# A change to a kernel

A Trainium2 kernel in raw Bass. Each change is traced through the code before it is run; then its result is given, and at the end why.

## The inputs

The reference program's inputs, by name, type and shape:

~~~text
x: float32 [64, 128, 512]
cond_1024: float32 [64, 512]
L0_cond_Wz: float32 [1024, 512]
L0_cond_bz: float32 [512]
L0_cond_Wr: float32 [1024, 512]
L0_cond_br: float32 [512]
L0_cond_Wh: float32 [1024, 512]
L0_cond_bh: float32 [512]
L0_cond_Wp: float32 [512, 512]
L0_cond_bp: float32 [512]
~~~

## The kernel

This version passes the check below. Lines that stand in the diff are not repeated here, as marked.

~~~python
from contextlib import ExitStack
import concourse.bass as bass
from concourse import mybir
ALU = mybir.AluOpType
ACT = mybir.ActivationFunctionType
F32 = mybir.dt.float32
F32R = mybir.dt.float32r
F16 = mybir.dt.float16
U32 = mybir.dt.uint32
AX_X = mybir.AxisListType.X
# ... lines 11 to 23 stand in the diff
    D = wr.shape[0] - H
    assert D == H == KC * P
    T = BLOCKS * BLOCK
# ... lines 27 to 34 stand in the diff
             C: wh[D:, :].rearrange(rows, p=P), PROP: wp.rearrange(rows, p=P)}
    with ExitStack() as ctx:
        def sb(name, shape, dt=F32):
# ... lines 38 to 57 stand in the diff
        h_prop = sb("h_prop", [P, KC, B])
        h_split = sb("h_split", [P, KC, 2, B], F16)
        q_split = sb("q_split", [P, KC, 2, B], F16)
        p_split = q_split
        gate = [sb(f"gate{g}", [P, KC, B]) for g in range(4)]
# ... lines 63 to 89 stand in the diff
        x_hi_ready, x_lo_ready = sem("x_hi_ready"), sem("x_lo_ready")
        x_group_summed, x_group_out = sem("x_group_summed"), sem("x_group_out")
# ... lines 92 to 98 stand in the diff
        h_hi_ready, h_lo_ready = sem("h_hi_ready"), sem("h_lo_ready")
        p_hi_ready, p_lo_ready = sem("p_hi_ready"), sem("p_lo_ready")
        out_ready = sem("out_ready")
        def propagates(t):
            return t % CHUNK == CHUNK - 1 and t < T - 1
# ... lines 104 to 110 stand in the diff
            def load_x(m):
                sp.dma_start(x_blk[m % RING][:], x[m]).then_inc(x_loaded[m % RING], 16)
            def load_rec(g):
# ... lines 114 to 131 stand in the diff
                if m + RING < BLOCKS:
                    sp.wait_ge(stored[m % RING], 16 * (m // RING + 1))
                    load_x(m + RING)
            for n in range(RING):
                sp.wait_ge(stored[n], 16 * len(range(n, BLOCKS, RING)))
# ... lines 137 to 286 stand in the diff
                dve.wait_ge(h_prop_ready, n + 1)
                nc.vector.tensor_copy(h_split[:, half, 0, :], h_prop[:, half, :]).then_inc(h_hi_ready, 1)
            for n, half in enumerate(HALVES):
# ... lines 290 to 309 stand in the diff
                m, s = divmod(t, BLOCK)
                props = props_before(t)
                h_in = h_prop if t % CHUNK == 0 else h_even_odd[(t - 1) % 2]
                h_out = h_even_odd[t % 2]
                for n, half in enumerate(HALVES):
                    dve.wait_ge(gate_ready[R], 2 * t + n + 1)
                    nc.vector.tensor_tensor(q_split[:, half, 0, :], gate[R][:, half, :], h_in[:, half, :], ALU.mult).then_inc(q_hi_ready, 1)
                for half in HALVES:
                    nc.vector.tensor_tensor(q_full[:, half, :], gate[R][:, half, :], h_in[:, half, :], ALU.mult).then_inc(q_full_ready, 1)
                for n, half in enumerate(HALVES):
                    dve.wait_ge(q_hi_ready, 2 * t + n + 1)
                    dve.wait_ge(q_full_ready, 2 * t + n + 1)
                    subtract_hi(q_full, q_split, half).then_inc(q_lo_ready, 1)
                dve.wait_ge(gate_ready[Z], t + 1)
                nc.vector.scalar_tensor_tensor(out=keep[:], in0=gate[Z][:], scalar=-1.0, in1=h_in[:], op0=ALU.add,
                                               op1=ALU.mult).then_inc(keep_ready, 1)
                for n, half in enumerate(HALVES):
                    dve.wait_ge(gate_ready[C], 2 * t + n + 1)
                    nc.vector.scalar_tensor_tensor(out=new[:, half, :], in0=gate[C][:, half, :], scalar=h_scale,
                                                   in1=gate[Z][:, half, :], op0=ALU.mult, op1=ALU.mult).then_inc(new_ready, 1)
                dve.wait_ge(keep_ready, t + 1)
                prop = propagates(t)
                split = p_split if prop else h_split
                hi, lo, count = (p_hi_ready, p_lo_ready, 2 * props) if prop else (h_hi_ready, h_lo_ready, 2 * t + 2)
                for n, half in enumerate(HALVES):
                    dve.wait_ge(new_ready, 2 * t + n + 1)
                    nc.vector.tensor_tensor(split[:, half, 0, :], new[:, half, :], keep[:, half, :], ALU.subtract).then_inc(hi, 1)
                for half in HALVES:
                    nc.vector.tensor_tensor(h_out[:, half, :], new[:, half, :], keep[:, half, :], ALU.subtract).then_inc(h_new_ready, 1)
                for n, half in enumerate(HALVES):
                    dve.wait_ge(hi, count + n + 1)
                    dve.wait_ge(h_new_ready, 2 * t + n + 1)
# ... lines 342 to 349 stand in the diff
                        nc.vector.tensor_scalar(h_split[:, half, 0, :], gate[PROP][:, half, :], h_scale, None,
                                                ALU.mult).then_inc(h_hi_ready, 1)
                    for half in HALVES:
                        nc.vector.tensor_scalar(h_prop[:, half, :], gate[PROP][:, half, :], h_scale, None,
                                                ALU.mult).then_inc(h_prop_ready, 1)
                    for n, half in enumerate(HALVES):
                        dve.wait_ge(h_hi_ready, 2 * t + n + 3)
                        dve.wait_ge(h_prop_ready, 2 * props + n + 3)
# ... lines 358 to 374 stand in the diff
                        pe.wait_ge(x_hi_ready, k + 1)
                        pe.wait_ge(x_lo_ready, k + 1)
                    pe.wait_ge(win_hi_ready[g], k + 1)
                    pe.wait_ge(win_lo_ready[g], k + 1)
                    for j in range(KC):
# ... lines 380 to 414 stand in the diff
                        mm = nc.tensor.matmul(acc[g][:, j, :], weights[g][:, k, j * P:(j + 1) * P], values[:, k, lo, :],
                                              start=False, stop=False, skip_group_check=True)
                return mm
            LOW, HIGH = range(KC)[HALVES[0]], range(KC)[HALVES[1]]
            for g in range(GATES):
                pe.wait_ge(wrec_hi_ready[g], 1)
# ... lines 421 to 430 stand in the diff
                rec(R, wrec_hi, h_split, LOW, 0)
                pe.wait_ge(h_hi_ready, 2 * t + 2)
                rec(R, wrec_lo, h_split, HIGH, 0)
                rec(R, wrec_hi, h_split, HIGH, 0)
                pe.wait_ge(h_lo_ready, 2 * t + 1)
                rec(R, wrec_hi, h_split, LOW, 1)
                pe.wait_ge(seed_ready[Z], t + 1)
                rec(Z, wrec_lo, h_split, LOW, 0)
                pe.wait_ge(h_lo_ready, 2 * t + 2)
                rec(R, wrec_hi, h_split, HIGH, 1).then_inc(product_done[R], 1)
                rec(Z, wrec_hi, h_split, LOW, 0)
# ... lines 442 to 447 stand in the diff
                rec(C, wrec_hi, q_split, LOW, 0)
# ... lines 449 to 466 stand in the diff
                    rec(PROP, wrec_hi, p_split, LOW, 0)
                    pe.wait_ge(p_hi_ready, 2 * props + 2)
                    rec(PROP, wrec_lo, p_split, HIGH, 0)
                    rec(PROP, wrec_hi, p_split, HIGH, 0)
                    pe.wait_ge(p_lo_ready, 2 * props + 1)
# ... lines 472 to 481 stand in the diff
    from concourse.bass_utils import run_bass_kernel_spmd
    B, T, D = x.shape
    kc, blocks = D // P, T // BLOCK
    x = np.asarray(x)
    x_laid = x.reshape(B, blocks, BLOCK, kc, P).transpose(1, 4, 3, 2, 0)
    h0_laid = np.asarray(cond_1024).reshape(B, kc, P).transpose(2, 1, 0)
    biases = np.stack([np.asarray(b).reshape(kc, P).T for b in (L0_cond_br, L0_cond_bz, L0_cond_bh, L0_cond_bp)], axis=1)
    given = {"x": x_laid, "h0": h0_laid, "wz": L0_cond_Wz, "wr": L0_cond_Wr, "wh": L0_cond_Wh, "wp": L0_cond_Wp, "biases": biases}
    arrays = {f"{n}_dram": np.ascontiguousarray(np.asarray(a)) for n, a in given.items()}
    nc = bacc.Bacc("TRN2", target_bir_lowering=False, num_devices=1)
    args = [nc.dram_tensor(n, a.shape, mybir.dt.from_np(a.dtype), kind="ExternalInput").ap() for n, a in arrays.items()]
    out = nc.dram_tensor("out_dram", x_laid.shape, F32, kind="ExternalOutput").ap()
    gru_kernel(nc, *args, out)
    result = run_bass_kernel_spmd(nc, [arrays], core_ids=[0])
    got = result.results[0]["out_dram"]
    return np.ascontiguousarray(got.transpose(4, 0, 3, 2, 1)).reshape(B, T, D)
~~~

## The check

Each version is built for the chip and then run in the instruction-level simulator with its race detector on. The run must end, and the outputs must be finite and agree with the reference within bounds. A version can fail by a data race, a semaphore race, a deadlock, NaN or inf, wrong values, a read of memory that it has not written, or a refusal by the build. The simulator fills memory that was never written with NaN and refuses most reads of bytes that still belong to an earlier tile.

## Change 1, to the kernel above

~~~diff
--- before.py
+++ after.py
@@ -11,13 +11,16 @@
 P = 128
 CHUNK = 4
 BLOCK = 8
-RING = 3
+RING = 4
 R, Z, C, PROP = range(4)
 GATES = 3
 EXP_MASK = 0x7F800000
 TOP = 14
-TINY = 2.0**-40
-SPLIT_AT = {2: 0, 4: 1, 5: 2, 6: 3}
+FLOOR = 2.0**-47
+AHEAD = 2
+MAG_AT = {1: (0, 1), 2: (2, 3)}
+SCALE_AT = 4
+SPLIT_AT = {5: (0, 1), 6: (2, 3)}
 def gru_kernel(nc, x, h0, wz, wr, wh, wp, biases, out):
     BLOCKS, _, KC, _, B = x.shape
     H = wp.shape[0]
@@ -27,8 +30,33 @@
     N = BLOCK * B
     GROUPS = GATES * KC
     PER_GROUP = 3 * KC
-    FILL = GROUPS * PER_GROUP // BLOCK
+    PER_BLOCK = GROUPS * PER_GROUP
     BANKS = 4
+    LAST = BLOCKS - 1
+    HALF = BLOCK // 2
+    TAIL = 2 * PER_BLOCK // (BLOCK + HALF)
+    def group_of(n):
+        if n < GROUPS * LAST:
+            m, n = divmod(n, GROUPS)
+            steps = slice(0, BLOCK)
+        else:
+            half, n = divmod(n - GROUPS * LAST, GROUPS)
+            m, steps = LAST, slice(half * HALF, (half + 1) * HALF)
+        g, j = divmod(n, KC)
+        return m, g, j, steps
+    def groups_for(g, t):
+        m, s = divmod(t, BLOCK)
+        before = GROUPS * m + (GROUPS if m == LAST and s >= HALF else 0)
+        return before + KC * (g + 1)
+    def issued(t):
+        m, s = divmod(t, BLOCK)
+        if t >= BLOCK * (LAST - 1):
+            return PER_BLOCK * LAST + min(TAIL * (t + 1 - BLOCK * (LAST - 1)), 2 * PER_BLOCK)
+        first = PER_BLOCK + AHEAD * PER_GROUP if m == 0 else PER_BLOCK * (m + 1)
+        return first + (PER_BLOCK * (m + 2) - first) * (s + 1) // BLOCK
+    def fill_of(t):
+        first = issued(t - 1) if t else PER_BLOCK + AHEAD * PER_GROUP
+        return first, (first + issued(t)) // 2, issued(t)
     rows = "(k p) n -> p k n"
     w_in = {R: wr[0:D, :].rearrange(rows, p=P), Z: wz[0:D, :].rearrange(rows, p=P), C: wh[0:D, :].rearrange(rows, p=P)}
     w_rec = {R: wr[D:, :].rearrange(rows, p=P), Z: wz[D:, :].rearrange(rows, p=P),
@@ -38,20 +66,20 @@
             return ctx.enter_context(nc.sbuf_tensor(name, shape, dt))
         def sem(name):
             return ctx.enter_context(nc.semaphore(name))
-        win_hi = [sb(f"win_hi{g}", [P, KC, H], F32R) for g in range(GATES)]
-        win_lo = [sb(f"win_lo{g}", [P, KC, H], F32R) for g in range(GATES)]
+        win_hi = [sb(f"win_hi{g}", [P, KC, H], F16) for g in range(GATES)]
+        win_lo = [sb(f"win_lo{g}", [P, KC, H], F16) for g in range(GATES)]
         wrec_hi = [sb(f"wrec_hi{g}", [P, KC, H], F16) for g in range(4)]
         wrec_lo = [sb(f"wrec_lo{g}", [P, KC, H], F16) for g in range(4)]
         bias = sb("bias", [P, 4, KC])
         prop_bias = sb("prop_bias", [P, KC, B])
         x_blk = [sb(f"x_blk{n}", [P, KC, BLOCK, B]) for n in range(RING)]
-        x_hi = [sb(f"x_hi{n}", [P, KC, N], F32R) for n in range(2)]
-        x_lo = [sb(f"x_lo{n}", [P, KC, N], F32R) for n in range(2)]
+        x_hi = [sb(f"x_hi{n}", [P, KC, N], F16) for n in range(2)]
+        x_lo = [sb(f"x_lo{n}", [P, KC, N], F16) for n in range(2)]
         x_part = [sb(f"x_part{n}", [P, GATES, KC, BLOCK, B]) for n in range(2)]
         def stage_in(g):
             return x_part[0][:, g].rearrange("p j s b -> p (j s b)").rearrange("p (k n) -> p k n", k=KC)
         stage_rec = [x_part[1][:, g].rearrange("p j s b -> p (j s b)").rearrange("p (k n) -> p k n", k=KC) for g in range(GATES)]
-        stage_rec.append(x_blk[2][:].rearrange("p k s b -> p (k s b)").rearrange("p (k n) -> p k n", k=KC))
+        stage_rec.append(x_blk[RING - 1][:].rearrange("p k s b -> p (k s b)").rearrange("p (k n) -> p k n", k=KC))
         HALVES = [slice(0, KC // 2), slice(KC // 2, KC)]
         WHOLE = [slice(0, KC)]
         h_even_odd = [sb("h_even", [P, KC, B]), sb("h_odd", [P, KC, B])]
@@ -63,27 +91,41 @@
         q_full = sb("q_full", [P, KC, B])
         keep = sb("keep", [P, KC, B])
         new = sb("new", [P, KC, B])
-        ones = new
-        HS = 4
-        mag = sb("mag", [P, 5])
-        pow2 = sb("pow2", [P, 5])
-        inv_pow2 = sb("inv_pow2", [P, 5])
-        scale = sb("scale", [P, 5])
-        unscale = sb("unscale", [P, 5])
+        floor = keep
+        ones = sb("ones", [P, P])
+        HS, WIN, XM = 4, 5, 5 + GATES
+        mag = sb("mag", [P, XM])
+        mag_win = sb("mag_win", [P, KC])
+        mag_x = [sb(f"mag_x{n}", [P, KC]) for n in range(2)]
+        pow2 = sb("pow2", [P, XM])
+        inv_pow2 = sb("inv_pow2", [P, XM])
+        scale = sb("scale", [P, XM])
+        unscale = sb("unscale", [P, XM])
         seed_scale = sb("seed_scale", [P, 4])
+        x_pow2 = sb("x_pow2", [P, 2])
+        x_inv_pow2 = sb("x_inv_pow2", [P, 2])
+        x_scale = sb("x_scale", [P, 2])
+        part_unscale = sb("part_unscale", [P, 2, GATES])
+        warm = sb("warm", [P, 1])
         h_scale, h_unscale = scale[:, HS:HS + 1], unscale[:, HS:HS + 1]
         acc_bank = [ctx.enter_context(nc.psum_tensor(f"acc{g}", [P, 2, KC, B], F32)) for g in range(4)]
         acc = [bank[:, 0] for bank in acc_bank]
-        mag_sum = acc[PROP][:, 0, :]
+        def mag_sum(col):
+            bank = col if col < HS else col - WIN if WIN <= col < XM else PROP
+            return acc_bank[bank][:, 1, 0, col:col + 1]
         x_acc = [ctx.enter_context(nc.psum_tensor(f"x_acc{n}", [P, N], F32)) for n in range(BANKS)]
         h0_loaded, bias_loaded = sem("h0_loaded"), sem("bias_loaded")
         win_loaded = [[sem(f"win_loaded{g}_{k}") for k in range(KC)] for g in range(GATES)]
         wrec_loaded = [sem(f"wrec_loaded{g}") for g in range(4)]
         x_first_loaded = [sem(f"x_first_loaded{k}") for k in range(KC)]
         x_loaded, stored = [sem(f"x_loaded{n}") for n in range(RING)], [sem(f"stored{n}") for n in range(RING)]
-        mag_ready, mag_reduced = sem("mag_ready"), sem("mag_reduced")
-        scale_step, scale_ready, unscale_ready = sem("scale_step"), sem("scale_ready"), sem("unscale_ready")
-        seed_scale_ready, acc_opened = sem("seed_scale_ready"), sem("acc_opened")
+        floor_ready, acc_opened, warm_ready = sem("floor_ready"), sem("acc_opened"), sem("warm_ready")
+        mag_ready = [sem(f"mag_ready{g}") for g in range(XM)]
+        mag_reduced = [sem(f"mag_reduced{g}") for g in range(XM)]
+        mag_x_ready, mag_x_reduced = sem("mag_x_ready"), sem("mag_x_reduced")
+        pow2_ready, scale_ready, unscale_ready = ([sem(f"{what}_ready{g}") for g in range(XM)] for what in ("pow2", "scale", "unscale"))
+        x_pow2_ready, x_scale_ready, part_unscale_ready = sem("x_pow2_ready"), sem("x_scale_ready"), sem("part_unscale_ready")
+        seed_scale_ready = [sem(f"seed_scale_ready{g}") for g in range(4)]
         win_hi_ready, win_lo_ready = ([sem(f"win_{part}_ready{g}") for g in range(GATES)] for part in ("hi", "lo"))
         wrec_hi_ready, wrec_lo_ready = ([sem(f"wrec_{part}_ready{g}") for g in range(4)] for part in ("hi", "lo"))
         ones_ready, prop_bias_ready = sem("ones_ready"), sem("prop_bias_ready")
@@ -92,7 +134,7 @@
         seed_ready = [sem(f"seed_ready{g}") for g in range(4)]
         product_done = [sem(f"product_done{g}") for g in range(4)]
         gate_ready = [sem(f"gate_ready{g}") for g in range(4)]
-        GATE_COUNT = {R: 2, Z: 1, C: 2, PROP: 2}
+        PARTS = {R: 2, Z: 1, C: 2, PROP: 2}
         q_hi_ready, q_full_ready, q_lo_ready = sem("q_hi_ready"), sem("q_full_ready"), sem("q_lo_ready")
         keep_ready, new_ready = sem("keep_ready"), sem("new_ready")
         h_new_ready, h_prop_ready = sem("h_new_ready"), sem("h_prop_ready")
@@ -104,7 +146,7 @@
         def props_before(t):
             return t // CHUNK
         def x_loads(m):
-            return 16 * (m // RING + 1)
+            return 16 * (m // RING + (1 if m % RING else 0))
         block = ctx.enter_context(nc.Block())
         @block.sync
         def _(sp):
@@ -114,18 +156,20 @@
                 sp.dma_start(stage_rec[g], w_rec[g]).then_inc(wrec_loaded[g], 16)
             for k in range(KC):
                 sp.dma_start(x_blk[0][:, k], x[0, :, k]).then_inc(x_first_loaded[k], 16)
+            for k in range(KC):
                 sp.dma_start(stage_in(R)[:, k, :], w_in[R][:, k, :]).then_inc(win_loaded[R][k], 16)
-            sp.dma_start(h_prop[:], h0).then_inc(h0_loaded, 16)
             sp.dma_start(bias[:], biases).then_inc(bias_loaded, 16)
             for g in (Z, C):
                 for k in range(KC):
                     sp.dma_start(stage_in(g)[:, k, :], w_in[g][:, k, :]).then_inc(win_loaded[g][k], 16)
+            sp.dma_start(h_prop[:], h0).then_inc(h0_loaded, 16)
+            load_x(1)
             for g in range(4):
                 load_rec(g)
-            load_x(1)
+            load_x(2)
             sp.wait_ge(wrec_hi_ready[PROP], 1)
             sp.wait_ge(wrec_lo_ready[PROP], 1)
-            load_x(2)
+            load_x(3)
             for m in range(BLOCKS):
                 sp.wait_ge(out_ready, BLOCK * (m + 1))
                 sp.dma_start(out[m], x_blk[m % RING][:]).then_inc(stored[m % RING], 16)
@@ -137,150 +181,218 @@
         @block.scalar
         def _(act):
             def split_x(m, k):
-                if m:
-                    act.wait_ge(x_loaded[m % RING], x_loads(m) - (16 if m % RING == 0 else 0))
-                else:
-                    act.wait_ge(x_first_loaded[k], 16)
-                nc.scalar.copy(x_hi[m % 2][:, k, :], x_blk[m % RING][:, k].rearrange("p s b -> p (s b)")).then_inc(x_hi_ready, 1)
-            def copy_group(m, n):
-                act.wait_ge(x_group_summed, GROUPS * m + n + 1)
-                g, j = divmod(n, KC)
-                nc.scalar.activation(x_part[m % 2][:, g, j].rearrange("p s b -> p (s b)"), x_acc[n % BANKS][:],
-                                     ACT.Identity, bias=bias[:, g, j:j + 1]).then_inc(x_group_out, 1)
+                act.wait_ge(x_scale_ready, m + 1)
+                nc.scalar.activation(x_hi[m % 2][:, k, :], x_blk[m % RING][:, k].rearrange("p s b -> p (s b)"), ACT.Copy,
+                                     scale=x_scale[:, m % 2:m % 2 + 1]).then_inc(x_hi_ready, 1)
+            def copy_group(n):
+                m, g, j, steps = group_of(n)
+                act.wait_ge(x_group_summed, n + 1)
+                if m == 0:
+                    act.wait_ge(part_unscale_ready, g + 1)
+                elif j == 0:
+                    act.wait_ge(part_unscale_ready, GATES + m)
+                    if m == 1:
+                        act.wait_ge(wrec_lo_ready[g], 1)
+                cols = (steps.stop - steps.start) * B
+                nc.scalar.activation(x_part[m % 2][:, g, j, steps].rearrange("p s b -> p (s b)"), x_acc[n % BANKS][:, 0:cols],
+                                     ACT.Identity, bias=bias[:, g, j:j + 1],
+                                     scale=part_unscale[:, m % 2, g:g + 1]).then_inc(x_group_out, 1)
             def split_in(g, k):
-                act.wait_ge(win_loaded[g][k], 16)
-                nc.scalar.copy(win_hi[g][:, k, :], stage_in(g)[:, k, :]).then_inc(win_hi_ready[g], 1)
+                act.wait_ge(scale_ready[WIN + g], 1)
+                nc.scalar.activation(win_hi[g][:, k, :], stage_in(g)[:, k, :], ACT.Copy,
+                                     scale=scale[:, WIN + g:WIN + g + 1]).then_inc(win_hi_ready[g], 1)
             def split_rec(g):
-                act.wait_ge(scale_ready, g + 2)
+                act.wait_ge(scale_ready[g], 1)
                 nc.scalar.activation(wrec_hi[g][:], stage_rec[g], ACT.Copy, scale=scale[:, g:g + 1]).then_inc(wrec_hi_ready[g], 1)
             def squash(g, func, count, halves):
-                act.wait_ge(product_done[g], count)
+                act.wait_ge(product_done[g], count + 1)
                 for half in halves:
                     nc.scalar.activation(gate[g][:, half, :], acc[g][:, half, :], func, scale=unscale[:, g:g + 1]).then_inc(gate_ready[g], 1)
             def seed(g, t):
                 if t == 0:
-                    act.wait_ge(x_group_out, KC * (g + 1))
                     act.wait_ge(acc_opened, 1)
+                    act.wait_ge(seed_scale_ready[g], 1)
                 else:
-                    act.wait_ge(gate_ready[g], GATE_COUNT[g] * t)
-                    if t % BLOCK == 0:
-                        act.wait_ge(x_group_out, GROUPS * (t // BLOCK) + KC * (g + 1))
+                    act.wait_ge(gate_ready[g], PARTS[g] * t)
+                if t % BLOCK == 0 or t == T - HALF:
+                    act.wait_ge(x_group_out, groups_for(g, t))
                 added = x_part[t // BLOCK % 2][:, g, :, t % BLOCK, :]
                 nc.scalar.activation(acc[g], added, ACT.Copy, scale=seed_scale[:, g:g + 1]).then_inc(seed_ready[g], 1)
             def seed_prop(n):
                 if n:
-                    act.wait_ge(gate_ready[PROP], GATE_COUNT[PROP] * n)
+                    act.wait_ge(gate_ready[PROP], PARTS[PROP] * n)
+                else:
+                    act.wait_ge(acc_opened, 1)
+                    act.wait_ge(seed_scale_ready[PROP], 1)
+                    act.wait_ge(prop_bias_ready, KC)
                 nc.scalar.activation(acc[PROP], prop_bias[:], ACT.Copy, scale=seed_scale[:, PROP:PROP + 1]).then_inc(seed_ready[PROP], 1)
+            act.wait_ge(warm_ready, 1)
+            nc.scalar.activation(warm[:], warm[:], ACT.Sigmoid)
             for k in range(KC):
                 split_x(0, k)
+            for k in range(KC):
                 split_in(R, k)
-            for g in (Z, C):
-                for k in range(KC):
-                    split_in(g, k)
             act.wait_ge(bias_loaded, 16)
+            act.wait_ge(ones_ready, 1)
+            for j in range(KC):
+                nc.scalar.activation(prop_bias[:, j, :], ones[:, 0:B], ACT.Copy, scale=bias[:, PROP, j:j + 1]).then_inc(prop_bias_ready, 1)
+            for k in range(KC):
+                split_in(Z, k)
             for n in range(KC):
-                copy_group(0, n)
-            split_rec(R)
+                copy_group(n)
+            for k in range(KC):
+                split_in(C, k)
             for k in range(KC):
                 split_x(1, k)
             for n in range(KC, 2 * KC):
-                copy_group(0, n)
-            split_rec(Z)
-            split_rec(C)
-            split_rec(PROP)
-            for n in range(2 * KC, GROUPS):
-                copy_group(0, n)
-            act.wait_ge(seed_scale_ready, 4)
+                copy_group(n)
+            for g in range(GATES):
+                split_rec(g)
+            for n in range(2 * KC, GROUPS + AHEAD):
+                copy_group(n)
             for g in range(GATES):
                 seed(g, 0)
-            act.wait_ge(prop_bias_ready, KC)
-            seed_prop(0)
             for t in range(T):
                 m, s = divmod(t, BLOCK)
-                fills = m + 1 < BLOCKS
-                first = FILL * s // PER_GROUP
-                middle = (FILL * s + FILL // 2) // PER_GROUP
-                last = FILL * (s + 1) // PER_GROUP
-                squash(R, ACT.Sigmoid, t + 1, HALVES)
-                squash(Z, ACT.Sigmoid, t + 1, WHOLE)
+                first, middle, last = (n // PER_GROUP for n in fill_of(t))
+                squash(R, ACT.Sigmoid, t, HALVES)
+                squash(Z, ACT.Sigmoid, t, WHOLE)
                 if t + 1 < T:
                     seed(R, t + 1)
                     seed(Z, t + 1)
-                squash(C, ACT.Tanh, t + 1, HALVES)
+                squash(C, ACT.Tanh, t, HALVES)
                 if s in SPLIT_AT and m + 2 < BLOCKS:
-                    split_x(m + 2, SPLIT_AT[s])
+                    for k in SPLIT_AT[s]:
+                        split_x(m + 2, k)
+                if t == 2:
+                    split_rec(PROP)
+                    seed_prop(0)
                 if propagates(t):
-                    if fills:
-                        for n in range(first, middle):
-                            copy_group(m + 1, n)
-                    squash(PROP, ACT.Tanh, props_before(t) + 1, HALVES)
-                    if fills:
-                        for n in range(middle, last):
-                            copy_group(m + 1, n)
-                    seed_prop(props_before(t) + 1)
-                elif fills:
+                    for n in range(first, middle):
+                        copy_group(n)
+                    squash(PROP, ACT.Tanh, props_before(t), HALVES)
+                    for n in range(middle, last):
+                        copy_group(n)
+                    if props_before(t) + 1 < T // CHUNK - 1:
+                        seed_prop(props_before(t) + 1)
+                else:
                     for n in range(first, last):
-                        copy_group(m + 1, n)
+                        copy_group(n)
                 if t + 1 < T:
                     seed(C, t + 1)
         @block.vector
         def _(dve):
             def flat(ap):
                 return ap.rearrange("p k b -> p (k b)")
-            steps_done = [0]
-            def small(ins):
-                steps_done[0] += 1
-                ins.then_inc(scale_step, 1)
-                dve.wait_ge(scale_step, steps_done[0])
-            def magnitude(col, src, least):
-                small(nc.vector.tensor_reduce(mag[:, col:col + 1], src, AX_X, ALU.max, apply_absolute_value=True))
-                nc.vector.tensor_scalar(mag[:, col:col + 1], mag[:, col:col + 1], least, None, ALU.max).then_inc(mag_ready, 1)
-            def make_scale(col, n):
+            def magnitude(col, src):
+                nc.vector.tensor_reduce(mag[:, col:col + 1], src, AX_X, ALU.max, apply_absolute_value=True).then_inc(mag_ready[col], 1)
+            def x_magnitude(m, k):
+                nc.vector.tensor_reduce(mag_x[m % 2][:, k:k + 1], x_blk[m % RING][:, k].rearrange("p s b -> p (s b)"), AX_X, ALU.max,
+                                        apply_absolute_value=True).then_inc(mag_x_ready, 1)
+            def powers(pow2_out, inv_out, col, done):
+                nc.vector.tensor_scalar(inv_out.bitcast(U32), mag_sum(col).bitcast(U32), EXP_MASK, EXP_MASK,
+                                        ALU.bitwise_and, ALU.bitwise_xor).then_inc(done, 1)
+                nc.vector.tensor_scalar(pow2_out.bitcast(U32), mag_sum(col).bitcast(U32), EXP_MASK, None,
+                                        ALU.bitwise_and).then_inc(done, 1)
+            def make_scale(col):
                 one = slice(col, col + 1)
-                dve.wait_ge(mag_reduced, n)
-                small(nc.vector.tensor_scalar(pow2[:, one].bitcast(U32), mag_sum[:, one].bitcast(U32), EXP_MASK, None,
-                                              ALU.bitwise_and))
-                small(nc.vector.tensor_scalar(inv_pow2[:, one].bitcast(U32), pow2[:, one].bitcast(U32), EXP_MASK, None,
-                                              ALU.bitwise_xor))
-                nc.vector.tensor_scalar(scale[:, one], inv_pow2[:, one], 2.0 ** (TOP - 1), None, ALU.mult).then_inc(scale_ready, 1)
-                dve.wait_ge(scale_ready, n)
-                if col == HS:
-                    nc.vector.tensor_scalar(unscale[:, one], pow2[:, one], 2.0**-TOP, None, ALU.mult).then_inc(unscale_ready, 1)
-                    dve.wait_ge(unscale_ready, 1)
+                dve.wait_ge(mag_reduced[col], 1)
+                powers(pow2[:, one], inv_pow2[:, one], col, pow2_ready[col])
+                dve.wait_ge(pow2_ready[col], 1)
+                nc.vector.tensor_scalar(scale[:, one], inv_pow2[:, one], 2.0 ** (TOP - 1), None, ALU.mult).then_inc(scale_ready[col], 1)
+                dve.wait_ge(pow2_ready[col], 2)
+                if col >= HS:
+                    nc.vector.tensor_scalar(unscale[:, one], pow2[:, one], 2.0**-TOP, None, ALU.mult).then_inc(unscale_ready[col], 1)
+                    if col > HS:
+                        dve.wait_ge(unscale_ready[col], 1)
+                        nc.vector.tensor_scalar(part_unscale[:, 0, col - WIN:col - WIN + 1], unscale[:, one], x_pow2[:, 0:1], 2.0**-TOP,
+                                                ALU.mult, ALU.mult).then_inc(part_unscale_ready, 1)
                 else:
-                    nc.vector.tensor_scalar(seed_scale[:, one], scale[:, one], h_scale, None, ALU.mult).then_inc(seed_scale_ready, 1)
                     nc.vector.tensor_scalar(unscale[:, one], pow2[:, one], h_unscale, 2.0**-TOP, ALU.mult,
-                                            ALU.mult).then_inc(unscale_ready, 1)
-            def rec_magnitude(g):
-                dve.wait_ge(wrec_loaded[g], 16)
-                magnitude(g, flat(stage_rec[g]), TINY)
+                                            ALU.mult).then_inc(unscale_ready[col], 1)
+                    dve.wait_ge(scale_ready[col], 1)
+                    nc.vector.tensor_scalar(seed_scale[:, one], scale[:, one], h_scale, None, ALU.mult).then_inc(seed_scale_ready[col], 1)
+            def make_x_scale(m):
+                one = slice(m % 2, m % 2 + 1)
+                dve.wait_ge(mag_x_reduced, m + 1)
+                powers(x_pow2[:, one], x_inv_pow2[:, one], XM + m, x_pow2_ready)
+                dve.wait_ge(x_pow2_ready, 2 * m + 1)
+                nc.vector.tensor_scalar(x_scale[:, one], x_inv_pow2[:, one], 2.0 ** (TOP - 1), None, ALU.mult).then_inc(x_scale_ready, 1)
+                dve.wait_ge(x_pow2_ready, 2 * m + 2)
+                if m:
+                    nc.vector.tensor_scalar(part_unscale[:, m % 2, :], unscale[:, WIN:WIN + GATES], x_pow2[:, one], 2.0**-TOP,
+                                            ALU.mult, ALU.mult).then_inc(part_unscale_ready, 1)
             def split_in(g, k):
+                dve.wait_ge(scale_ready[WIN + g], 1)
                 dve.wait_ge(win_hi_ready[g], k + 1)
-                nc.vector.tensor_tensor(win_lo[g][:, k, :], stage_in(g)[:, k, :], win_hi[g][:, k, :].bitcast(F32),
-                                        ALU.subtract).then_inc(win_lo_ready[g], 1)
+                nc.vector.scalar_tensor_tensor(out=win_lo[g][:, k, :], in0=stage_in(g)[:, k, :], scalar=scale[:, WIN + g:WIN + g + 1],
+                                               in1=win_hi[g][:, k, :], op0=ALU.mult, op1=ALU.subtract).then_inc(win_lo_ready[g], 1)
             def split_rec(g):
+                dve.wait_ge(scale_ready[g], 1)
                 dve.wait_ge(wrec_hi_ready[g], 1)
                 nc.vector.scalar_tensor_tensor(out=flat(wrec_lo[g][:]), in0=flat(stage_rec[g]), scalar=scale[:, g:g + 1],
                                                in1=flat(wrec_hi[g][:]), op0=ALU.mult, op1=ALU.subtract).then_inc(wrec_lo_ready[g], 1)
             def split_x(m, k):
+                dve.wait_ge(x_scale_ready, m + 1)
                 dve.wait_ge(x_hi_ready, KC * m + k + 1)
-                nc.vector.tensor_tensor(x_lo[m % 2][:, k, :], x_blk[m % RING][:, k].rearrange("p s b -> p (s b)"),
-                                        x_hi[m % 2][:, k, :].bitcast(F32), ALU.subtract).then_inc(x_lo_ready, 1)
+                nc.vector.scalar_tensor_tensor(out=x_lo[m % 2][:, k, :], in0=x_blk[m % RING][:, k].rearrange("p s b -> p (s b)"),
+                                               scalar=x_scale[:, m % 2:m % 2 + 1], in1=x_hi[m % 2][:, k, :],
+                                               op0=ALU.mult, op1=ALU.subtract).then_inc(x_lo_ready, 1)
+            nc.vector.memset(warm[:], 0.0).then_inc(warm_ready, 1)
             nc.vector.memset(ones[:], 1.0).then_inc(ones_ready, 1)
-            for k in range(KC):
+            nc.vector.memset(floor[:], FLOOR).then_inc(floor_ready, 1)
+            for k in range(KC):
+                dve.wait_ge(x_first_loaded[k], 16)
+                x_magnitude(0, k)
+            for k in range(KC):
+                dve.wait_ge(win_loaded[R][k], 16)
+                nc.vector.tensor_reduce(mag_win[:, k:k + 1], stage_in(R)[:, k, :], AX_X, ALU.max,
+                                        apply_absolute_value=True).then_inc(mag_ready[WIN + R], 1)
+                if k == 1:
+                    make_x_scale(0)
+            split_x(0, 0)
+            make_scale(WIN + R)
+            split_in(R, 0)
+            split_x(0, 1)
+            split_in(R, 1)
+            for k in range(KC):
+                dve.wait_ge(win_loaded[Z][k], 16)
+            magnitude(WIN + Z, flat(stage_in(Z)))
+            for k in (2, 3):
                 split_x(0, k)
                 split_in(R, k)
+            make_scale(WIN + Z)
+            for k in range(KC):
+                dve.wait_ge(win_loaded[C][k], 16)
+            magnitude(WIN + C, flat(stage_in(C)))
+            for k in range(KC):
+                split_in(Z, k)
             dve.wait_ge(h0_loaded, 16)
-            magnitude(HS, flat(h_prop[:]), 1.0)
-            for k in range(KC):
-                split_in(Z, k)
-            dve.wait_ge(bias_loaded, 16)
-            dve.wait_ge(ones_ready, 1)
-            for j in range(KC):
-                nc.vector.tensor_scalar(prop_bias[:, j, :], ones[:, j, :], bias[:, PROP, j:j + 1], None, ALU.mult).then_inc(prop_bias_ready, 1)
+            nc.vector.tensor_reduce(mag[:, HS:HS + 1], flat(h_prop[:]), AX_X, ALU.max, apply_absolute_value=True).then_inc(unscale_ready[HS], 1)
+            dve.wait_ge(x_loaded[1], 16)
+            x_magnitude(1, 0)
+            dve.wait_ge(unscale_ready[HS], 1)
+            nc.vector.tensor_scalar(mag[:, HS:HS + 1], mag[:, HS:HS + 1], 1.0, None, ALU.max).then_inc(mag_ready[HS], 1)
+            make_scale(WIN + C)
             for k in range(KC):
                 split_in(C, k)
-            make_scale(HS, 1)
+            make_scale(HS)
+            for k in range(1, KC):
+                x_magnitude(1, k)
+            dve.wait_ge(wrec_loaded[R], 16)
+            magnitude(R, flat(stage_rec[R]))
+            make_x_scale(1)
+            dve.wait_ge(wrec_loaded[Z], 16)
+            magnitude(Z, flat(stage_rec[Z]))
+            make_scale(R)
+            for k in range(KC):
+                split_x(1, k)
+            dve.wait_ge(wrec_loaded[C], 16)
+            magnitude(C, flat(stage_rec[C]))
+            make_scale(Z)
+            split_rec(R)
+            make_scale(C)
+            split_rec(Z)
             for half in HALVES:
                 nc.vector.tensor_scalar(h_prop[:, half, :], h_prop[:, half, :], h_scale, None, ALU.mult).then_inc(h_prop_ready, 1)
             for n, half in enumerate(HALVES):
@@ -290,20 +402,7 @@
                 dve.wait_ge(h_hi_ready, n + 1)
                 nc.vector.tensor_tensor(h_split[:, half, 1, :], h_prop[:, half, :], h_split[:, half, 0, :],
                                         ALU.subtract).then_inc(h_lo_ready, 1)
-            rec_magnitude(R)
-            rec_magnitude(Z)
-            make_scale(R, 2)
-            rec_magnitude(C)
-            make_scale(Z, 3)
-            split_rec(R)
-            for k in range(KC):
-                split_x(1, k)
-            rec_magnitude(PROP)
-            make_scale(C, 4)
-            split_rec(Z)
-            make_scale(PROP, 5)
             split_rec(C)
-            split_rec(PROP)
             def subtract_hi(full, split, half):
                 return nc.vector.tensor_tensor(split[:, half, 1, :], full[:, half, :], split[:, half, 0, :], ALU.subtract)
             for t in range(T):
@@ -342,8 +441,21 @@
                     subtract_hi(h_out, split, half).then_inc(lo, 1)
                 nc.vector.scalar_tensor_tensor(out=x_blk[m % RING][:, :, s, :], in0=h_out[:], scalar=h_unscale,
                                                in1=x_blk[m % RING][:, :, s, :], op0=ALU.mult, op1=ALU.add).then_inc(out_ready, 1)
-                if s in SPLIT_AT and m + 2 < BLOCKS:
-                    split_x(m + 2, SPLIT_AT[s])
+                if m + 2 < BLOCKS:
+                    for k in MAG_AT.get(s, ()):
+                        dve.wait_ge(x_loaded[(m + 2) % RING], x_loads(m + 2))
+                        x_magnitude(m + 2, k)
+                    if s == SCALE_AT:
+                        make_x_scale(m + 2)
+                    for k in SPLIT_AT.get(s, ()):
+                        split_x(m + 2, k)
+                if t == 0:
+                    dve.wait_ge(wrec_loaded[PROP], 16)
+                    magnitude(PROP, flat(stage_rec[PROP]))
+                if t == 1:
+                    make_scale(PROP)
+                if t == 2:
+                    split_rec(PROP)
                 if prop:
                     for n, half in enumerate(HALVES):
                         dve.wait_ge(gate_ready[PROP], 2 * props + n + 1)
@@ -358,17 +470,58 @@
                         subtract_hi(h_prop, h_split, half).then_inc(h_lo_ready, 1)
         @block.tensor
         def _(pe):
-            def x_product(g, j, m, k, part, bank):
+            def x_product(g, j, m, k, part, bank, steps):
                 weights, values = ((win_hi, x_hi), (win_hi, x_lo), (win_lo, x_hi))[part]
-                return nc.tensor.matmul(x_acc[bank][:], weights[g][:, k, j * P:(j + 1) * P], values[m % 2][:, k, :],
+                cols = (steps.stop - steps.start) * B
+                return nc.tensor.matmul(x_acc[bank][:, 0:cols], weights[g][:, k, j * P:(j + 1) * P],
+                                        values[m % 2][:, k, steps.start * B:steps.stop * B],
                                         start=k == 0 and part == 0, stop=k == KC - 1 and part == 2)
-            def reduce_magnitude(n):
-                col = [HS, R, Z, C, PROP][n]
-                pe.wait_ge(mag_ready, n + 1)
-                if n:
-                    pe.wait_ge(unscale_ready, n)
-                nc.tensor.matmul(mag_sum[:, col:col + 1], ones[:].rearrange("p k b -> p (k b)")[:, 0:P], mag[:, col:col + 1],
-                                 start=True, stop=True).then_inc(mag_reduced, 1)
+            def add_magnitude(col, of):
+                return nc.tensor.matmul(mag_sum(col), ones[:], of,
+                                        start=False, stop=False, skip_group_check=True)
+            def reduce_magnitude(col):
+                pe.wait_ge(mag_ready[col], 1)
+                if col < PROP:
+                    pe.wait_ge(pow2_ready[WIN + col], 2)
+                elif col == PROP:
+                    pe.wait_ge(x_pow2_ready, 4)
+                elif col == HS:
+                    pe.wait_ge(x_pow2_ready, 2)
+                add_magnitude(col, mag[:, col:col + 1]).then_inc(mag_reduced[col], 1)
+            def reduce_x_magnitude(m):
+                pe.wait_ge(mag_x_ready, KC * (m + 1))
+                if m == 1:
+                    pe.wait_ge(pow2_ready[HS], 2)
+                elif m:
+                    pe.wait_ge(seed_ready[PROP], props_before(BLOCK * (m - 2) + SCALE_AT) + 1)
+                for k in range(KC):
+                    mm = add_magnitude(XM + m, mag_x[m % 2][:, k:k + 1])
+                mm.then_inc(mag_x_reduced, 1)
+            def fill(first, last):
+                for i in range(first, last):
+                    n, c = divmod(i, PER_GROUP)
+                    m, g, j, steps = group_of(n)
+                    k, part = divmod(c, 3)
+                    if c == 0:
+                        if n == GROUPS * m:
+                            pe.wait_ge(x_hi_ready, KC * (m + 1))
+                            pe.wait_ge(x_lo_ready, KC * (m + 1))
+                        pe.wait_ge(x_group_out, n + 1 - BANKS)
+                    mm = x_product(g, j, m, k, part, n % BANKS, steps)
+                    if c == PER_GROUP - 1:
+                        mm.then_inc(x_group_summed, 1)
+            pe.wait_ge(ones_ready, 1)
+            pe.wait_ge(floor_ready, 1)
+            for g in range(4):
+                for n in range(2):
+                    mm = nc.tensor.matmul(acc_bank[g][:, n].rearrange("p k b -> p (k b)"), ones[:],
+                                          floor[:].rearrange("p k b -> p (k b)"), start=n == 0, stop=False, skip_group_check=True)
+            mm.then_inc(acc_opened, 1)
+            reduce_x_magnitude(0)
+            pe.wait_ge(mag_ready[WIN + R], KC)
+            for k in range(KC):
+                mm = add_magnitude(WIN + R, mag_win[:, k:k + 1])
+            mm.then_inc(mag_reduced[WIN + R], 1)
             for g in range(GATES):
                 for k in range(KC):
                     if g == R:
@@ -380,35 +533,23 @@
                         if g and k == 0:
                             pe.wait_ge(x_group_out, KC * (g - 1) + j + 1)
                         for part in range(3):
-                            mm = x_product(g, j, 0, k, part, j)
+                            mm = x_product(g, j, 0, k, part, j, slice(0, BLOCK))
                         if k == KC - 1:
                             mm.then_inc(x_group_summed, 1)
-                    if (g, k) == (R, KC - 1):
-                        pe.wait_ge(ones_ready, 1)
-                        reduce_magnitude(0)
+                    if (g, k) == (R, 1):
+                        reduce_magnitude(WIN + Z)
+                    if (g, k) == (R, 3):
+                        reduce_magnitude(WIN + C)
                     if (g, k) == (Z, 1):
-                        reduce_magnitude(1)
+                        reduce_magnitude(HS)
+                    if (g, k) == (Z, 2):
+                        reduce_x_magnitude(1)
+                        reduce_magnitude(R)
                     if (g, k) == (Z, 3):
-                        reduce_magnitude(2)
-                    if (g, k) == (C, 0):
-                        reduce_magnitude(3)
-                    if (g, k) == (C, 2):
-                        reduce_magnitude(4)
-            pe.wait_ge(unscale_ready, 5)
-            for g in range(4):
-                mm = nc.tensor.matmul(acc[g].rearrange("p k b -> p (k b)"), win_hi[R][:, 0, 0:P], x_hi[0][:, 0, 0:KC * B],
-                                      start=True, stop=True)
-            mm.then_inc(acc_opened, 1)
-            def fill(m, first, count):
-                for c in range(first, first + count):
-                    n, c = divmod(c, PER_GROUP)
-                    g, j = divmod(n, KC)
-                    k, part = divmod(c, 3)
-                    if c == 0:
-                        pe.wait_ge(x_group_out, GROUPS * m + n + 1 - BANKS)
-                    mm = x_product(g, j, m, k, part, n % BANKS)
-                    if c == PER_GROUP - 1:
-                        mm.then_inc(x_group_summed, 1)
+                        reduce_magnitude(Z)
+                    if (g, k) == (C, 1):
+                        reduce_magnitude(C)
+            fill(PER_BLOCK, PER_BLOCK + AHEAD * PER_GROUP)
             def rec(g, weights, values, k_of, lo):
                 for k in k_of:
                     for j in range(KC):
@@ -421,10 +562,7 @@
                 pe.wait_ge(wrec_lo_ready[g], 1)
             for t in range(T):
                 m, s = divmod(t, BLOCK)
-                fills = m + 1 < BLOCKS
-                if s == 0 and fills:
-                    pe.wait_ge(x_hi_ready, KC * (m + 2))
-                    pe.wait_ge(x_lo_ready, KC * (m + 2))
+                first, middle, last = fill_of(t)
                 pe.wait_ge(seed_ready[R], t + 1)
                 pe.wait_ge(h_hi_ready, 2 * t + 1)
                 rec(R, wrec_lo, h_split, LOW, 0)
@@ -442,6 +580,7 @@
                 rec(Z, wrec_lo, h_split, HIGH, 0)
                 rec(Z, wrec_hi, h_split, HIGH, 0)
                 rec(Z, wrec_hi, h_split, LOW, 1)
+                rec(Z, wrec_hi, h_split, HIGH[:1], 1)
                 pe.wait_ge(seed_ready[C], t + 1)
                 pe.wait_ge(q_hi_ready, 2 * t + 1)
                 rec(C, wrec_lo, q_split, LOW, 0)
@@ -449,18 +588,23 @@
                 pe.wait_ge(q_hi_ready, 2 * t + 2)
                 rec(C, wrec_lo, q_split, HIGH, 0)
                 rec(C, wrec_hi, q_split, HIGH, 0)
-                rec(Z, wrec_hi, h_split, HIGH, 1).then_inc(product_done[Z], 1)
+                rec(Z, wrec_hi, h_split, HIGH[1:], 1).then_inc(product_done[Z], 1)
                 pe.wait_ge(q_lo_ready, 2 * t + 1)
                 rec(C, wrec_hi, q_split, LOW, 1)
                 pe.wait_ge(q_lo_ready, 2 * t + 2)
                 rec(C, wrec_hi, q_split, HIGH, 1).then_inc(product_done[C], 1)
+                if t == 1:
+                    reduce_magnitude(PROP)
+                if s == SCALE_AT and m + 2 < BLOCKS:
+                    reduce_x_magnitude(m + 2)
                 if propagates(t):
                     props = props_before(t)
-                    if fills:
-                        fill(m + 1, FILL * s, FILL // 2)
+                    fill(first, middle)
                     if props == 0:
                         pe.wait_ge(wrec_hi_ready[PROP], 1)
                         pe.wait_ge(wrec_lo_ready[PROP], 1)
+                    if s > SCALE_AT and m + 2 < BLOCKS:
+                        pe.wait_ge(x_pow2_ready, 2 * (m + 3))
                     pe.wait_ge(seed_ready[PROP], props + 1)
                     pe.wait_ge(p_hi_ready, 2 * props + 1)
                     rec(PROP, wrec_lo, p_split, LOW, 0)
@@ -472,10 +616,9 @@
                     rec(PROP, wrec_hi, p_split, LOW, 1)
                     pe.wait_ge(p_lo_ready, 2 * props + 2)
                     rec(PROP, wrec_hi, p_split, HIGH, 1).then_inc(product_done[PROP], 1)
-                    if fills:
-                        fill(m + 1, FILL * s + FILL // 2, FILL - FILL // 2)
-                elif fills:
-                    fill(m + 1, FILL * s, FILL)
+                    fill(middle, last)
+                else:
+                    fill(first, last)
 def kernel(x, cond_1024, L0_cond_Wz, L0_cond_bz, L0_cond_Wr, L0_cond_br, L0_cond_Wh, L0_cond_bh, L0_cond_Wp, L0_cond_bp):
     import numpy as np
     import concourse.bacc as bacc
~~~

### Trace

1. The diff, hunk by hunk.
- Constants: RING 4, AHEAD 2, MAG_AT, SCALE_AT, SPLIT_AT; helpers `group_of`, `groups_for`, `issued`, `fill_of`.
- SBUF: `win_*`, `x_hi`, `x_lo` become F16; a fourth `x_blk`; `ones` of its own; `floor = keep`; new `mag_x`, `x_scale`, `part_unscale`, `warm`.
- PSUM: `mag_sum(col)` moves to the upper half of each `acc_bank`. Semaphores become per column.
- SP: h0 and x loads are reordered. ACT: scaled splits, an unscaling `copy_group`, PROP work at t=2.
- DVE: new startup order, x scaling in the loop. PE: floor opening, new reductions, `fill` by global index, Z's last product cut in two.

2. Sizes. `stage_in` views KC*8*B elements as KC rows of H=KC*P. SPLIT_AT's indices 0 to 3 fit KC=4, so H=512, B=64, N=512. A bank of [2,4,64] fp32 is 2048 bytes, one PSUM bank. The four acc and four x_acc banks make eight. In SBUF, win drops from 48 to 24 KiB and the x splits from 32 to 16, while x_blk grows by 8 KiB: the total shrinks. About 130 semaphores are named.

3. Floor opening. `start=n == 0` clears the bits of the whole bank and writes half 0; n=1 finds clear bits and overwrites. The Trainium skill's PSUM page gives exactly that rule. Each cell becomes 128*2^-47 = 2^-40, with its bit set. Later `start=False` adds accumulate, and ACT seeds leave the bits set, so recurrent products add onto seeds. `keep` is next written at t=0 after `gate_ready[Z]`, long after PE read the floor.

4. Can engines collide in an acc bank? Bank R takes WIN+R, then R. The second add waits `pow2_ready[WIN + col], 2`, both DVE reads. `seed(R,0)` waits `seed_scale_ready`, issued after `pow2_ready[col], 2`. Z and C follow the same form.
Bank PROP: x0, then HS (waits x_pow2 2), x1 (waits pow2[HS] 2), PROP at t=1 (waits 4), seed 0 (waits seed_scale). At t=4, x2 waits `seed_ready[PROP]` >= 2; seed 1 follows the t=3 squash. At t=7 PE waits `x_pow2_ready` 6 before PROP products. At t=12, props=3 asks for 4 seeds, and seed 3 comes after t=11. No pair is left unordered.

5. Arithmetic. The exponent xor gives 2/pow2, so scale is 2^14/pow2. Any element is below the sum, which is below 2*pow2, so the scaled value is below 2^15 and fits fp16. unscale = pow2*2^-14, and `part_unscale` multiplies both inverses. The floor keeps the exponent nonzero. With sums some hundreds of times a typical element, hi still lies far above fp16's small end and lo carries the residual.

6. Startup cycle? PE: floor, x0, WIN+R. DVE gives four x magnitudes, then mag_win 0 and 1, `make_x_scale(0)` (PE needs only x magnitudes), then mag_win 2 and 3. ACT splits x0 and win R. WIN+Z is reduced after (R,1), which needs lo 0 and 1, both issued before DVE waits for it. WIN+C follows (R,3), after lo 2 and 3. HS follows (Z,1); its magnitude is issued before `make_scale(WIN + C)`. At (Z,2), x1 and R need x_magnitude(1,*) and magnitude(R), both ahead of `make_x_scale(1)`. Z's magnitude needs only that. C is reduced at (C,1), whose bank waits are ACT's copies 4 to 7, before `split_rec`. `fill` of groups 12 and 13 needs x_out 9 and 10 and the x1 splits. No cycle appears.

7. Staging reuse. `copy_group` for block 0 overwrites `stage_in(g)` only after the sum that used every win_lo of g. Block 1 overwrites `stage_rec` after `wrec_lo_ready[g]`. `x_blk[3]` holds stage_rec[PROP]; SP waits both PROP splits before `load_x(3)`, while `load_x(2)` goes ahead of that wait, as DVE needs it at t=1. DVE's waits there are met by a load already queued.

8. PROP in the loop: DVE magnitude ends t=0, PE reduces after C at t=1, DVE scales at t=1, ACT and DVE split at t=2, PE uses it at t=3 after its waits. All are forward.

9. `x_loads`: m=1 gives 16; m=4 gives 16 on slot 0, whose first block used another semaphore; m=5 gives 32. Block m+2 needs block m-2 stored, which is past.

10. Fill counts: PER_GROUP 12, PER_BLOCK 144. Block 0 starts at 168; at t=6 issued is 168+105=273, group 22, and seed(Z,8) needs 20; at t=7 it is 288, 24 groups, enough for seed C. An ordinary block at s=6 has 126, 10 groups, against Z's 8. Tail: TAIL=288//12=24. By t=8*LAST-2, 14 groups of LAST exist; Z needs 8 of the first half. At t=T-5, seeds R and Z need 16 and 20; 22 were copied by t-1. C needs 24, after that step's copies. Later ranges are empty. PE and ACT take the same bounds and ACT floors them to whole groups, so each copied group was summed. A bank is reused after `n + 1 - BANKS` copies.

11. Double buffers in the loop. At s=4 of block m, `part_unscale`, `x_scale` and `mag_x` slot m%2 are rewritten. Block m's copies ended on ACT before the gates DVE has waited for, and its splits ended earlier still. `x_hi[m%2]` at s=5 and 6 replaces values whose sums ACT has already copied.

12. Removed waits. PE's `unscale_ready, 5` is gone; does ACT's squash read `unscale` unordered? ACT's seed waits `seed_scale_ready[g]`, issued on DVE after unscale; the Trainium skill describes the VectorE queue as strict FIFO.
A sharper case is `h_scale`/`h_unscale`: `make_scale(HS)` waits neither before `make_scale(R)` reads them. Between them DVE issues x_magnitude(1,1..3) and `make_x_scale(1)` waits `mag_x_reduced` 2, which PE raises after all eight x magnitudes. That return trip passes through a DVE instruction later than both writes. It closes if a later increment covers earlier instructions of the same FIFO. `unscale_ready[HS]` is borrowed once for the raw reduction, but its single wait of 1 precedes the second increment.

13. Operands: `scalar_tensor_tensor` with one fp32 [P,1] pointer matches the earlier wrec form; PSUM gives one input to each DVE op; ACT Copy takes a pointer scale as `seed` does. `HIGH[:1]` and `HIGH[1:]` are ranges over 2 and 3, both after `h_lo_ready` 2t+2.

14. Weighing: no certain fault was met. The riskiest access is DVE's read of `h_unscale` in `make_scale(R)`, closed by `dve.wait_ge(mag_x_reduced, m + 1)` through the FIFO. Next is the shared bank PROP, closed by `pe.wait_ge(x_pow2_ready, 2 * (m + 3))`. The forecast is a pass, with a data race as the leftover risk.

Verdict before the run: it passes the check (chance of passing: 82 in 100).

### Result

The version passed the check. It also gave the right result on a Trainium2 chip.

## Why change 1 passed

A near version failed with a data race:

~~~text
PsumBankConflict: PSUM bank conflict (core 0): PE WRITE(acc3) and the earlier DVE READ(acc3) both use PSUM bank 3, partitions 0-31, and nothing orders them: the earlier instruction is DVE instruction #43 and engine PE is only synchronized with DVE instructions through #41.
Prior Instruction I-3169 : DVE TensorScalarPtr out=[dt.uint32@pow2_set+7:[[8, 128], [1, 1]]] in=[dt.uint32@acc3_set+263:[[512, 128], [1, 1]], 2139095040] op0=AluOpType.bitwise_and reverse0=False op1=AluOpType.bypass reverse1=False apply_transpose=False is_tensor_scalar_addr=False is_scalar_tensor_tensor=False is_tensor_tensor_scan=False negate_second_output=False  update:S[pow2_ready7]++1
[cut]
~~~

From that version to this one (the hunks that bear on the fault; 8 others are left out):

~~~diff
--- before.py
+++ after.py
@@ -110,5 +111,7 @@
         acc_bank = [ctx.enter_context(nc.psum_tensor(f"acc{g}", [P, 2, KC, B], F32)) for g in range(4)]
         acc = [bank[:, 0] for bank in acc_bank]
-        mag_sum = acc_bank[PROP][:, 1, 0, :]
+        def mag_sum(col):
+            bank = col if col < HS else col - WIN if WIN <= col < XM else PROP
+            return acc_bank[bank][:, 1, 0, col:col + 1]
         x_acc = [ctx.enter_context(nc.psum_tensor(f"x_acc{n}", [P, N], F32)) for n in range(BANKS)]
         h0_loaded, bias_loaded = sem("h0_loaded"), sem("bias_loaded")
@@ -288,7 +291,7 @@
                                         apply_absolute_value=True).then_inc(mag_x_ready, 1)
             def powers(pow2_out, inv_out, col, done):
-                nc.vector.tensor_scalar(inv_out.bitcast(U32), mag_sum[:, col:col + 1].bitcast(U32), EXP_MASK, EXP_MASK,
+                nc.vector.tensor_scalar(inv_out.bitcast(U32), mag_sum(col).bitcast(U32), EXP_MASK, EXP_MASK,
                                         ALU.bitwise_and, ALU.bitwise_xor).then_inc(done, 1)
-                nc.vector.tensor_scalar(pow2_out.bitcast(U32), mag_sum[:, col:col + 1].bitcast(U32), EXP_MASK, None,
+                nc.vector.tensor_scalar(pow2_out.bitcast(U32), mag_sum(col).bitcast(U32), EXP_MASK, None,
                                         ALU.bitwise_and).then_inc(done, 1)
             def make_scale(col):
@@ -374,9 +377,9 @@
             for k in range(KC):
                 split_in(C, k)
+            make_scale(HS)
             for k in range(1, KC):
                 x_magnitude(1, k)
             dve.wait_ge(wrec_loaded[R], 16)
             magnitude(R, flat(stage_rec[R]))
-            make_scale(HS)
             make_x_scale(1)
             dve.wait_ge(wrec_loaded[Z], 16)
@@ -475,11 +478,21 @@
                                         start=k == 0 and part == 0, stop=k == KC - 1 and part == 2)
             def add_magnitude(col, of):
-                return nc.tensor.matmul(mag_sum[:, col:col + 1], ones[:].rearrange("p k b -> p (k b)")[:, 0:P], of,
+                return nc.tensor.matmul(mag_sum(col), ones[:], of,
                                         start=False, stop=False, skip_group_check=True)
             def reduce_magnitude(col):
                 pe.wait_ge(mag_ready[col], 1)
+                if col < PROP:
+                    pe.wait_ge(pow2_ready[WIN + col], 2)
+                elif col == PROP:
+                    pe.wait_ge(x_pow2_ready, 4)
+                elif col == HS:
+                    pe.wait_ge(x_pow2_ready, 2)
                 add_magnitude(col, mag[:, col:col + 1]).then_inc(mag_reduced[col], 1)
             def reduce_x_magnitude(m):
                 pe.wait_ge(mag_x_ready, KC * (m + 1))
+                if m == 1:
+                    pe.wait_ge(pow2_ready[HS], 2)
+                elif m:
+                    pe.wait_ge(seed_ready[PROP], props_before(BLOCK * (m - 2) + SCALE_AT) + 1)
                 for k in range(KC):
                     mm = add_magnitude(XM + m, mag_x[m % 2][:, k:k + 1])
@@ -597,4 +604,6 @@
                         pe.wait_ge(wrec_hi_ready[PROP], 1)
                         pe.wait_ge(wrec_lo_ready[PROP], 1)
+                    if s > SCALE_AT and m + 2 < BLOCKS:
+                        pe.wait_ge(x_pow2_ready, 2 * (m + 3))
                     pe.wait_ge(seed_ready[PROP], props + 1)
                     pe.wait_ge(p_hi_ready, 2 * props + 1)
~~~

The weakest point is the sum banks, which PE writes, DVE reads and ACT seeds. The rule comes from the Trainium skill's PSUM page: two engines in one bank and quadrant must be ordered, even on different columns. The checker enforces it.

The near version kept every sum in `mag_sum = acc_bank[PROP][:, 1, 0, :]`, and `reduce_magnitude` waited only for `mag_ready[col]`. Counting DVE instructions, #41 is the 1.0 clamp that raises `mag_ready[HS]`. Instruction #43 is the second read in `powers` for column 7, WIN+C, as `pow2_ready7` and offset 263 = 256 + 7 show. PE, synchronized through #41, wrote acc3 next. The PE instruction is cut from the message; it is likely the HS reduction.

Here `bank = col if col < HS else col - WIN if WIN <= col < XM else PROP` puts WIN+C in bank 2 and HS in bank 3, so that pair no longer shares a bank. Bank mates are ordered: `pe.wait_ge(pow2_ready[WIN + col], 2)` covers R, Z and C. In bank 3, waits on `x_pow2_ready` and `pow2_ready[HS]` chain x0, HS, x1 and PROP. Later x sums wait for `seed_ready[PROP]`, and `pe.wait_ge(x_pow2_ready, 2 * (m + 3))` holds back the PROP products.

The trace in hindsight. The forecast was right. Step 4 decided it: it pairs each bank's sums and names the wait between them, including "HS (waits x_pow2 2)", although step 14 ranked the `h_unscale` read above the banks. Step 11 has one false detail: `mag_x` slot m%2 is rewritten at s=1 and s=2, as `MAG_AT` gives, not at s=4. It does no harm, since DVE had already waited in `make_x_scale(m)` for the PE sum that read the slot. Recounted: 168, 273, 22, 126, 10 and 14 in step 10, and the seed counts 2 and 4 in step 4.

Step 12 left open whether a later increment covers earlier DVE writes of `unscale`. The checker accepts this program, where `make_scale(HS)` precedes `x_magnitude(1, k)`; that order without the return trip was not run. The chip gave the right result. Step 2 inferred KC = 4 from the split indices.

To carry over. When small sums from PE share a PSUM bank in separate columns, list for each bank every write and every read on another engine, and find the wait that orders each neighbouring pair. A wait that only announces the next operand does not cover reads issued after it.
